# A change to a kernel

A Trainium2 kernel in Tile. Each change is traced through the code before it is run; then its result is given, and at the end why.

## The inputs

The reference program's inputs, by name, type and shape:

~~~text
L0_attn_x: float32 [8, 512, 128]
L0_attn_time_maa_x: float32 [1, 1, 128]
L0_attn_time_maa: float32 [4, 1, 1, 128]
L0_attn_time_maa_w1: float32 [128, 128]
L0_attn_time_maa_w2: float32 [4, 128, 32]
L0_attn_time_decay: float32 [1, 1, 128]
L0_attn_time_decay_w1: float32 [64, 128]
L0_attn_time_decay_w2: float32 [128, 64]
L0_attn_time_aaaaa: float32 [1, 1, 128]
L0_attn_time_aaa_w1: float32 [16, 128]
L0_attn_time_aaa_w2: float32 [128, 16]
L0_attn_time_kkk_w1: float32 [16, 128]
L0_attn_time_kkk_w2: float32 [128, 16]
L0_attn_gate_w1: float32 [128, 128]
L0_attn_gate_w2: float32 [128, 128]
L0_attn_time_misc_a: float32 [1, 1, 128]
L0_attn_ma_w1: float32 [16, 128]
L0_attn_ma_w2: float32 [128, 16]
L0_attn_time_misc_k: float32 [1, 1, 128]
L0_attn_mk_w1: float32 [16, 128]
L0_attn_mk_w2: float32 [128, 16]
L0_attn_receptance: float32 [128, 128]
L0_attn_key_w: float32 [128, 128]
L0_attn_value: float32 [128, 128]
L0_attn_output: float32 [128, 128]
L0_attn_ln_w: float32 [128]
L0_attn_ln_b: float32 [128]
L0_attn_time_faaaa: float32 [128]
L0_ffn_Wr: float32 [48, 128]
L0_ffn_W1: float32 [48, 4, 128, 128]
L0_ffn_b1: float32 [48, 4, 128]
L0_ffn_W2: float32 [48, 4, 128, 32]
L0_ffn_b2: float32 [48, 4, 32]
L1_attn_Wq: float32 [256, 128]
L1_attn_Wk: float32 [256, 128]
L1_attn_Wv: float32 [128, 128]
L1_attn_Wo: float32 [128, 128]
L1_ffn_Wg: float32 [128, 8]
L1_ffn_W1: float32 [8, 128, 512]
L1_ffn_b1: float32 [8, 512]
L1_ffn_W2: float32 [8, 512, 128]
L1_ffn_b2: float32 [8, 128]
L2_attn_qkv_w: float32 [128, 384]
L2_attn_qkv_b: float32 [384]
L2_attn_out_w: float32 [128, 128]
L2_attn_out_b: float32 [128]
L2_attn_g_attn: float32 [128]
L2_attn_b_attn: float32 [128]
L2_attn_g1: float32 [128]
L2_attn_b1: float32 [128]
L2_attn_g2: float32 [128]
L2_attn_b2: float32 [128]
L2_attn_w_ctx: float32 [128, 128]
L2_attn_w_x: float32 [128, 128]
L2_attn_b_inl: float32 [128]
L2_attn_ff_w1: float32 [128, 512]
L2_attn_ff_b1: float32 [512]
L2_attn_ff_w2: float32 [512, 128]
L2_attn_ff_b2: float32 [128]
L2_ffn_w1_w: float32 [512, 128]
L2_ffn_w1_s: float32 [512]
L2_ffn_w2_w: float32 [512, 128]
L2_ffn_w2_s: float32 [512]
L2_ffn_h1_w: float32 [512, 512]
L2_ffn_h1_s: float32 [512]
L2_ffn_h2_w: float32 [512, 512]
L2_ffn_h2_s: float32 [512]
L2_ffn_w3_w: float32 [128, 512]
L2_ffn_w3_s: float32 [128]
L3_attn_W_in: float32 [128, 812]
L3_attn_W_out: float32 [256, 128]
L3_attn_dt_bias: float32 [4]
L3_attn_B_bias: float32 [4, 128]
L3_attn_C_bias: float32 [4, 128]
L3_attn_B_norm_w: float32 [128]
L3_attn_C_norm_w: float32 [128]
L3_attn_D: float32 [4]
L3_ffn_Wq: float32 [128, 128]
L3_ffn_Wk: float32 [128, 128]
L3_ffn_Wv: float32 [128, 128]
L3_ffn_Wo: float32 [128, 128]
L3_ffn_Wff: float32 [128, 128]
~~~

## The kernel

This version passes the check below. Parts that the changes do not touch are left out, as marked.

~~~python
from contextlib import ExitStack, contextmanager
from itertools import chain
import numpy as np
import concourse.bass as bass
import concourse.tile as tile
from concourse import mybir
from concourse.masks import make_identity
F32 = mybir.dt.float32
BF16 = mybir.dt.bfloat16
I32 = mybir.dt.int32
U32 = mybir.dt.uint32
AF = mybir.ActivationFunctionType
ALU = mybir.AluOpType
AX = mybir.AxisListType
PSUM = bass.MemoryType.PSUM
DRAM = bass.MemoryType.DRAM
P = 128
B = 8
T = 512
C = 128
N = B * T
NT = N // P
JT = T // P
H = 16
LAG = 2
# ... lines 26 to 29 left out
class Pack:
    def __init__(self):
        self.parts, self.at, self.n = [], {}, 0
    def add(self, name, a, row=0):
        assert a.ndim == 2 and row + a.shape[0] <= P
        self.parts.append((a, row, self.n))
        self.at[name] = (row, a.shape[0], self.n, a.shape[1])
        self.n += a.shape[1]
    def array(self):
        out = np.zeros((P, self.n), np.float32)
        for a, row, col in self.parts:
            out[row : row + a.shape[0], col : col + a.shape[1]] = a
        return out
class Consts:
    def __init__(self, tile_, at):
        self.t, self.at = tile_, at
    def __getitem__(self, name):
        row, rows, col, cols = self.at[name]
# ... lines 48 to 52 left out
def bc(ap, axis, n):
    a = ap.unsqueeze(axis)
    shape = list(a.shape)
    shape[axis] = n
    return a.to_broadcast(shape)
class Kern:
    def __init__(self, ctx, tc):
        self.ctx, self.tc, self.nc = ctx, tc, tc.nc
        nc = self.nc
        self.pers = ctx.enter_context(tc.tile_pool(name="pers", bufs=1))
        self.ps = None
        self.dram = ctx.enter_context(tc.tile_pool(name="dram", bufs=1, space=DRAM))
# ... lines 65 to 67 left out
        nc.gpsimd.memset(self.ones, 1.0)
# ... lines 69 to 75 stand in the diff
    def psum(self, tag, shape):
        pool, bufs = self.ps
        return pool.tile(list(shape), F32, tag=tag, name=tag, bufs=bufs[tag])
    def pa(self, shape=(P, 512)):
        return self.psum("pa", shape)
    def pf(self, shape=(P, 512)):
        return self.psum("pf", shape)
    def pu(self, n):
        return self.psum("pu", (P, n, 512))
    def evac(self, out, in_):
        self.n_evac += 1
        if self.n_evac % 2:
            self.nc.scalar.copy(out, in_)
        else:
            self.nc.vector.tensor_copy(out, in_)
    def load_consts(self, pool, ap, at, name):
        t = pool.tile([P, ap.shape[1]], F32, name=name)
        self.nc.sync.dma_start(t, ap)
        return Consts(t, at)
# ... lines 95 to 122 left out
    def to_features(self, src, dst, nt=NT, scale=None, bias=None):
        nc = self.nc
        for g in range(0, nt, 4):
# ... lines 126 to 130 left out
            if scale is not None:
# ... lines 132 to 134 left out
    def combine(self, pool, x, s, f_dram=None, f=None, x_dram=None):
        nc = self.nc
        G = 8
        for g in range(0, NT, G):
            sl = slice(g, g + G)
            if f_dram is not None:
# ... lines 141 to 148 left out
            if x_dram is not None:
# ... lines 150 to 152 left out
    def causal(self, a, n=None, src=None):
        pattern = [[1, P]] if n is None else [[0, n], [1, P]]
        self.nc.gpsimd.affine_select(
            a, a if src is None else src, pattern, ALU.is_ge, 0.0, base=0, channel_multiplier=-1
        )
    def score(self, kT, qT, g, i0, n_heads, c0, m, q0, pu, stop=True):
        for i in range(n_heads):
            r = slice((i0 + i) * 32, (i0 + i) * 32 + 32)
            self.nc.tensor.matmul(
                pu[:, i, 0:m], kT[r, g, c0 : c0 + P], qT[r, g, q0 : q0 + m], start=True, stop=stop
            )
    def weigh(self, po, va, at_, i0, n_heads, q0, first, last):
        m = T - q0
        for i in range(n_heads):
            o = slice((i0 + i) * 32, (i0 + i) * 32 + 32)
            self.nc.tensor.matmul(
                po[o, q0:], va[:, i, :], at_[:, i, 0:m], start=first, stop=last
            )
    def normalize(self, pool, out, po, count=None, more=None):
        nc = self.nc
        oT = pool.tile([P, T], F32, name="oT_n")
        self.evac(oT, po)
        ps = self.pf((P, JT, P))
        for qt in range(JT):
            nc.tensor.transpose(ps[:, qt, :], oT[:, qt * P : (qt + 1) * P], self.ident)
# ... lines 178 to 180 left out
        if count is None:
# ... lines 182 to 191 left out
        bufs = [pool.tile([P, JT, H, 32], F32, name=f"{name}{i}") for i in range(2)]
# ... lines 193 to 197 left out
    def project(self, pool, src, w, out, bias=None):
# ... lines 199 to 201 left out
        ps = self.pf((P, JT, C))
        for i in range(JT):
            if bias is not None:
                nc.tensor.matmul(ps[:, i, :], self.ones[0:1, :], bias, start=True, stop=False)
            nc.tensor.matmul(ps[:, i, :], sT[:, i * P : (i + 1) * P], w, start=bias is None, stop=True)
        self.evac(out, ps)
        return sT
    def zero_dram(self, pool, d, z=None):
        if z is None:
# ... lines 211 to 217 left out
def pack0(i):
# ... lines 219 to 252 left out
    for n in ("ln_w", "ln_b", "time_faaaa"):
        p.add(n, np.tile(g(n).reshape(H, 8), (B, 1)))
# ... lines 255 to 263 left out
    return p.at, big
def layer0(k, x, A, at):
    nc, tc = k.nc, k.tc
    x_tok = A["x"].rearrange("(j p) c -> p j c", p=P)
    xn_d = k.dram.tile([N, C], F32, name="xn0_d")
# ... lines 269 to 275 stand in the diff
        nc.gpsimd.memset(xT[:, :, 0:1], 0.0)
# ... lines 277 to 292 left out
        def front(jt):
            G = fp.tile([P, B, C], F32, name="Gt", bufs=2)
            F = {n: fp.tile([P, B, C], F32, name=n) for n in ("Rt", "EWt", "Kt", "Vt", "KNt", "Bt")}
            t0 = jt * P
            for hf in range(2):
                bs = slice(hf * 4, hf * 4 + 4)
                cur, prev = xT[:, bs, t0 + 1 : t0 + P + 1], xT[:, bs, t0 : t0 + P]
                ht = lambda nm, sh=(P, 4, C): hp.tile(list(sh), F32, name=nm)
# ... lines 301 to 308 left out
                for f in range(4):
# ... lines 310 to 312 left out
                    t.append(ht(f"xf{f}"))
# ... lines 314 to 352 left out
                nc.scalar.copy(G[:, bs, :], ps)
                ps = tokens((cur, own[:, 0]), (trg, own[:, 0]))
                nc.scalar.copy(F["Rt"][:, bs, :], ps)
                ps = tokens((cur, own[:, 3]), (tv_, own[:, 3]))
                nc.scalar.copy(F["Vt"][:, bs, :], ps)
# ... lines 358 to 374 left out
                nc.vector.scalar_tensor_tensor(yb, yb, 0.5, mk_, ALU.add, ALU.mult)
# ... lines 376 to 382 stand in the diff
            k.layernorm(tp, xn, xn, k.eps5)
# ... lines 384 to 390 left out
            for b in range(B):
                k.to_features(xn[:, b * JT : (b + 1) * JT, :], xT[:, b, 1:], nt=JT)
            HB = B // 2
            lg = tp1.tile([P, HB * T], F32, name="lg0")
# ... lines 395 to 402 left out
            best = tp1.tile([P, 2, CAP0], F32, name="best0")
            at_ = tp1.tile([P, CAP0], U32, name="at0")
# ... lines 405 to 414 left out
            tv = tp1.tile([P, 2, P], F32, name="tv0")
# ... lines 416 to 420 left out
            other = tp1.tile([P, 2, 2, E0], F32, name="other0")
            nc.vector.tensor_copy(other, ps)
            ge = tp1.tile([P, E0], F32, name="ge0")
            nc.vector.tensor_tensor(ge, tv[:, 0, 0:E0], other[:, 0, 0, :], ALU.is_ge)
            nc.vector.tensor_scalar(other[:, 0, 1, :], other[:, 0, 1, :], float(HB * T), None, ALU.add)
            d = tp1.tile([P, E0], F32, name="diff0")
# ... lines 427 to 438 left out
        ep = pool("l0e", 2)
        bp = pool("l0b", 1)
        up = pool("l0u", 2)
        def experts(ne=2):
            w1s, w2s, xgTs, hTs, pys, yTs = {}, {}, {}, {}, {}, {}
            def gather(e0):
# ... lines 445 to 453 left out
                for i in range(ne):
                    xg = ep.tile([P, C], F32, name="xg0", bufs=3)
# ... lines 456 to 460 left out
                xgT = ep.tile([P, ne, P], F32, name="xgT0")
                nc.scalar.copy(xgT, pt)
                for i in range(ne):
                    w1s[e0 + i], w2s[e0 + i], xgTs[e0 + i] = w1[:, i], w2[:, i], xgT[:, i, :]
            def hidden(e):
                ph = k.pf((P, 4, P))
                w1, xgT = w1s.pop(e), xgTs.pop(e)
                for s_ in range(4):
                    nc.tensor.matmul(ph[:, s_, :], w1[:, s_, :], xgT, start=True, stop=True)
                hT = hTs[e] = ep.tile([P, 4, P], F32, name="hT0")
# ... lines 471 to 474 left out
            def output(e):
                py = pys[e] = k.pf((P, 2, P))
                hT, w2 = hTs.pop(e), w2s.pop(e)
# ... lines 478 to 481 left out
                yT = yTs[e] = ep.tile([P, P], F32, name="yT0")
                nc.scalar.activation(yT, py[:, 0, :], AF.Identity, bias=cn["b2"][:, e : e + 1])
            def add(e):
                py = pys.pop(e)
                nc.tensor.transpose(py[:, 1, :], yTs.pop(e), k.ident)
                ys = ep.tile([P, C], F32, name="ys0")
# ... lines 488 to 503 left out
        def back(G, F):
# ... lines 505 to 522 left out
            work = lambda: hp.tile([P, 3, 4, C], F32, name="sg").rearrange("p a b c -> p (a b c)")[:, 0 : P * 8]
# ... lines 524 to 554 left out
        ready = back(*first)
        for jt in range(JT):
            G, KE, BK, Vs, Rs, bonus, kr = ready
            if jt + 1 < JT:
                ready = back(*front(jt + 1))
            Y = bp.tile([P, P, 8], F32, name="Y")
            yp = Y.rearrange("p (t s) v -> p t s v", s=2)
            for o in range(0, HT, SH):
# ... lines 563 to 577 left out
                for _ in range(2):
                    next(side, None)
# ... lines 580 to 614 left out
            t3 = fp.tile([P, B, C], F32, name="EWt").rearrange("p b (h n) -> p (b h) n", n=8)
# ... lines 616 to 631 left out
            YT = fp.tile([P, B, C], F32, name="Rt")
            oTs = fp.tile([P, B, P], F32, name="Kt")
# ... lines 634 to 640 left out
            for b0 in range(0, B, 4):
                oT = oTs[:, b0 : b0 + 4, :]
# ... lines 643 to 645 left out
                nc.scalar.copy(oT, ps)
                ps = k.pa((P, 4, C))
                for i in range(4):
                    nc.tensor.matmul(ps[:, i, :], oT[:, i, :], cn["output"], start=True, stop=True)
                if jt < JT - 1:
                    nc.scalar.copy(s_v[:, b0 : b0 + 4, jt, :], ps)
# ... lines 652 to 655 left out
def heads32(w, n):
    out = np.zeros((w.shape[0], 4, 4, 32), np.float32)
    out[:, :, :, :n] = w.reshape(w.shape[0], 4, 4, n)
    return out.reshape(w.shape[0], 4 * P)
def pack1(i):
# ... lines 661 to 665 left out
    p.add("Wo", g("Wo").T)
# ... lines 667 to 679 left out
    return p.at, big
# ... lines 681 to 687 stand in the diff
            nc.tensor.matmul(ps[:, j, :], xT[:, j * P : (j + 1) * P], cn["Wg"], start=True, stop=True)
# ... lines 689 to 694 left out
        for bit in range(29, -1, -1):
            cand = pool2.tile([P, E1], I32, name="cand")
# ... lines 697 to 702 left out
            keep = pool2.tile([P, E1], I32, name="keep")
# ... lines 704 to 726 left out
        ps = k.pa()
# ... lines 728 to 754 left out
        for e0 in range(0, E1, 4):
            es = slice(e0, e0 + 4)
            R = pool2.tile([P, 4, NT, 4, 8], F32, name="R", bufs=1)
            nc.gpsimd.memset(R, 0.0)
            oh = pool2.tile([P, 4, NT, 8], F32, name="oh", bufs=1)
# ... lines 760 to 767 left out
            for j0 in range(0, NT, J):
                for j in range(j0, j0 + J):
                    ol = pool2.tile([P, 4, P], F32, name="ol", bufs=J)
# ... lines 771 to 777 left out
            slots = pool2.tile([P, P], F32, name="slots")
            nc.scalar.copy(slots, acc)
# ... lines 780 to 785 left out
class Layer1:
    def __init__(self, k, cp, x, A, at):
# ... lines 788 to 791 left out
        self.cn = k.load_consts(cp, A["c1"], at, "c1")
# ... lines 793 to 801 left out
# ... lines 802 to 808 stand in the diff
# ... lines 809 to 813 left out
    def pools(self, pool):
        self.qp, self.sp, self.yp = pool("l1q", 2), pool("l1s", LAG + 2), pool("l1y", 2)
# ... lines 816 to 818 left out
    def choice_and_experts(self):
        k, nc, cn, A = self.k, self.k.nc, self.cn, self.A
# ... lines 821 to 827 stand in the diff
                w2 = wp.tile([P, 4, C], F32, name="w2_1")
                nc.sync.dma_start(w2.rearrange("p f c -> p (f c)"), A["w2_1"][:, e * 4 * C : (e + 1) * 4 * C])
                xg = ep.tile([P, 8, C], F32, name="xg1")
# ... lines 831 to 838 left out
                xgT = ep.tile([P, 2, 512], F32, name="xgT1")
# ... lines 840 to 846 left out
                for hf in range(2):
                    hT.append(ep.tile([P, 4, 512], F32, name="hT1"))
# ... lines 849 to 855 left out
                ys = ep.tile([P, 8, C], F32, name="ys1", bufs=1)
# ... lines 857 to 875 left out
    def begin(self, b):
        k, nc, cn, qp, xT = self.k, self.k.nc, self.cn, self.qp, self.xT
        q = self.q[b] = {}
        tk = slice(b * T, (b + 1) * T)
        q["qT"] = qp.tile([P, 4, T], F32, name="qT1")
        q["kT"] = qp.tile([P, 2, T], F32, name="kT1")
        for t in range(2):
            ts = slice(t * P, (t + 1) * P)
            ps = k.pa()
            nc.tensor.matmul(ps, cn["Wk"][:, ts], xT[:, tk], start=True, stop=True)
            k.evac(q["kT"][:, t, :], ps)
            yield
            ps = k.pa()
            nc.tensor.matmul(ps, cn["Wq"][:, ts], xT[:, tk], start=True, stop=True)
            for v in range(2):
                own = cn["own"][:, v : v + 1]
                if v:
                    nc.vector.tensor_scalar(q["qT"][:, 2 * t + v, :], ps, own, None, ALU.mult)
                else:
                    nc.scalar.activation(q["qT"][:, 2 * t + v, :], ps, AF.Copy, scale=own)
            yield
        V = qp.tile([P, JT, C], F32, name="V1", bufs=1)
        ps = k.pa((P, JT, C))
        for j in range(JT):
            t0 = (b * JT + j) * P
            nc.tensor.matmul(ps[:, j, :], xT[:, t0 : t0 + P], cn["Wv"], start=True, stop=True)
        nc.vector.tensor_copy(V, ps)
        nc.gpsimd.tensor_copy(
            self.by_head(self.va2[b % 2])[:, :, :, 0:8], V.rearrange("p j (h d) -> p j h d", d=8)
        )
        yield
        ps = k.pa((P, JT, C))
        nc.tensor.matmul(ps, k.half_causal, V, start=True, stop=False)
        for j in range(JT - 1):
            nc.tensor.matmul(
                ps[:, j + 1 :, :], k.half, bc(V[:, j, :], 1, JT - 1 - j), start=False, stop=(j == JT - 2)
            )
        q["hb"] = qp.tile([P, JT, C], F32, name="hb1")
        k.evac(q["hb"], ps)
        q["yb"] = self.yp.tile([P, JT, C], F32, name="yb1")
        yield
# ... lines 917 to 938 left out
    def sums(self, b, g, kc, at_):
# ... lines 940 to 950 left out
        if kc == JT - 1:
            q["oT"] = self.yp.tile([P, T], F32, name="oT1")
            k.evac(q["oT"], po)
    def group(self, b, g):
        k, nc, cn, yp, q = self.k, self.k.nc, self.cn, self.yp, self.q[b]
        oT = q["oT"]
        ps = k.pa((P, JT, P))
        for qt in range(JT):
            nc.tensor.transpose(ps[:, qt, :], oT[:, qt * P : (qt + 1) * P], k.ident)
        v = ps.rearrange("p t (h d) -> p t h d", d=32)
        of = lambda a: a.rearrange("p t (a i v d) -> p t a i v d", a=2, i=4, v=2)[:, :, g // 2, :, g % 2, :]
# ... lines 962 to 973 left out
        ps = k.pa((P, JT, C))
        for j in range(JT):
            nc.tensor.matmul(ps[:, j, :], sT[:, j * P : (j + 1) * P], cn["Wo"], start=True, stop=True)
        k.evac(self.s[:, b * JT : (b + 1) * JT, :], ps)
        yield
def layer1(k, x, A, at):
# ... lines 980 to 989 stand in the diff
            pass
        side = L.choice_and_experts()
        held = {}
        front = back = iter(())
        for u in range(len(units) + LAG):
            if u < len(units):
                b, g, kc = units[u]
                held[u] = L.weights(b, g, kc)
                if (g, kc) == (1, 0) and b + 1 < B:
                    front = L.begin(b + 1)
            next(side, None)
            next(front, None)
            if u >= LAG:
                wb, wg, wk = units[u - LAG]
                L.sums(wb, wg, wk, held.pop(u - LAG))
            next(back, None)
            if u >= LAG and wk == JT - 1:
                back = chain(back, L.group(wb, wg))
        for _ in chain(back, side):
            pass
        work.close()
        k.combine(pool("l1z", 2), x, L.s, f_dram=L.f_d)
FF2 = 512
ITERS = 8
def strips2(w):
    out = np.zeros((w.shape[0], 2, 4, 32), np.float32)
    out[:, :, :, :16] = w.reshape(w.shape[0], 2, 4, 16)
    return out.reshape(w.shape[0], 2 * P)
def pack2(i):
# ... lines 1019 to 1035 left out
    bk = bk.copy()
# ... lines 1037 to 1053 left out
    for n in ("h1", "h2", "w3"):
        m = f(n + "_w").T
        q.add(n, m.reshape(4, P, m.shape[1]).transpose(1, 0, 2).reshape(P, -1))
# ... lines 1057 to 1059 left out
    return (p.at, q.at), {"c2": p.array(), "f2": q.array()}
class BySequence:
# ... lines 1062 to 1070 left out
    def power(self, v):
        r = self.sp2.tile(list(v.shape), F32, name="rs")
        self.k.nc.gpsimd.tensor_tensor(r, v, self.k.minus_half.to_broadcast(list(v.shape)), ALU.pow)
# ... lines 1074 to 1085 left out
class Layer2(BySequence):
# ... lines 1087 to 1093 stand in the diff
        self.half_s = cp.tile([P, 4], F32, name="half_s")
        nc.vector.tensor_scalar(self.half_s, fn["w1_s"], 0.5, None, ALU.mult)
        self.both_s = cp.tile([P, 4], F32, name="both_s")
        nc.vector.tensor_tensor(self.both_s, self.half_s, fn["w2_s"], ALU.mult)
# ... lines 1098 to 1110 left out
        self.tp = pool("t", 2)
        self.ep = pool("e", LAG + 2)
# ... lines 1113 to 1116 left out
    def begin(self, b):
        k, nc, cn, tp = self.k, self.k.nc, self.cn, self.tp
# ... lines 1119 to 1156 left out
        ps = k.pa((P, JT, C))
# ... lines 1158 to 1166 left out
    def ffn(self, b):
        k, nc, fn, tp = self.k, self.k.nc, self.fn, self.tp
# ... lines 1169 to 1171 left out
        for o in range(4):
            os = slice(o * P, (o + 1) * P)
            p1, p2 = k.pa(), k.pa()
            nc.tensor.matmul(p1, fn["w1"][:, os], q["xT"], start=True, stop=True)
            nc.tensor.matmul(p2, fn["w2"][:, os], q["xT"], start=True, stop=True)
# ... lines 1177 to 1182 left out
        for n in ("h1", "h2"):
            src, hA = hA, hid()
            for o in range(4):
                ps = k.psum("ph", (P, T))
                for i in range(4):
# ... lines 1188 to 1190 left out
                    nc.tensor.matmul(ps, fn[n][:, c0 : c0 + P], src[:, i, :], start=(i == 0), stop=(i == 3))
                nc.scalar.activation(hA[:, o, :], ps, AF.Gelu, scale=fn[n + "_s"][:, o : o + 1])
# ... lines 1193 to 1204 left out
    def strip_scores(self, a, b, g, c0, m, q0, pu, i0, stop=True):
# ... lines 1206 to 1224 left out
        ps = k.pa((P, JT, P))
        for qt in range(JT):
# ... lines 1227 to 1242 left out
    def sums(self, b, g, kc, at_):
        k, nc, cn, tp, q = self.k, self.k.nc, self.cn, self.tp, self.q[b]
# ... lines 1245 to 1254 left out
        if kc == JT - 1:
            q["oT"] = tp.tile([P, T], F32, name="oT2")
            k.evac(q["oT"], po)
    def group(self, b, g):
        k, nc, cn, tp, q = self.k, self.k.nc, self.cn, self.tp, self.q[b]
        oT = q["oT"]
        ps = k.pa((P, JT, P))
        for qt in range(JT):
# ... lines 1263 to 1274 left out
        ps = k.pa((P, JT, C))
# ... lines 1276 to 1278 left out
        ps = k.pa()
        nc.tensor.matmul(ps, cn["out_w"], sT, start=True, stop=True)
        ctx = tp.tile([P, T], F32, name="ctx2", bufs=1)
        nc.scalar.activation(ctx, ps, AF.Identity, bias=self.out_bc, scale=100.0)
        yield 2.25
        ps = k.pa()
        nc.tensor.matmul(ps, cn["w_ctx"], ctx, start=True, stop=True)
        q["ctx"] = tp.tile([P, T], F32, name="cw2")
# ... lines 1287 to 1289 left out
        k, nc, cn, tp, q = self.k, self.k.nc, self.cn, self.tp, self.q.pop(b)
# ... lines 1291 to 1302 left out
            nc.vector.tensor_tensor(u, ps, q["ctx"], ALU.add)
# ... lines 1304 to 1311 left out
        ps = k.pa((P, JT, P))
# ... lines 1313 to 1347 left out
def layer2(k, x, A, at):
    with ExitStack() as ctx:
        ctx.enter_context(k.banks("l2p", pu=2, pf=1, pa=2, ph=1))
        L = Layer2(k, ctx, x, A, at)
        units = [(b, g, kc) for b in range(B) for g in range(4) for kc in range(JT)]
        held = {}
        ctx.enter_context(k.tc.manual_schedule(engines={mybir.EngineType.PE}))
        for _ in L.begin(0):
            pass
        U = 4 * JT
        PAIR = 2 * JT
        AHEAD = PAIR + 1
        def maxima(u):
            b, g, n = units[u]
            L.maxima(b, g, (n - 1) % JT)
        first = L.ffn(0)
        for u in range(AHEAD):
            maxima(u)
            next(first, None)
        L.put_maxima(0, 0)
        for _ in first:
            pass
        front = groups = rest = iter(())
        credit = 0.0
        def fill(u, second):
            nonlocal credit
            wide = 1.5 - u % JT
            share = (2.4 + 0.6 * wide, 2.4 - 0.6 * wide)[second] if u >= U else 1.8
            share += 0.3 - 0.6 * second
            passes = next(groups, None)
            if passes is None:
                passes = 0.0 if second and u % 2 == 0 else next(rest, 0.0)
            credit = min(credit, share) + share - passes
            while credit > 0.0:
                passes = next(front, None)
                if passes is None:
                    break
                credit -= passes
        for u in range(len(units) + LAG):
            b, n = divmod(u, U)
            if u < len(units):
                held[u] = L.weights(*units[u])
                if u % PAIR == PAIR - 1 and u + 1 < len(units):
                    L.put_maxima(units[u + 1][0], units[u + 1][1] // 2)
            fill(u, False)
            if u + AHEAD < len(units):
                maxima(u + AHEAD)
            fill(u, True)
            if u >= LAG:
                wb, g, kc = units[u - LAG]
                L.sums(wb, g, kc, held.pop(u - LAG))
                if kc == JT - 1:
                    groups = chain(groups, L.group(wb, g))
                    if g == 3:
                        rest = chain(rest, L.rest(wb))
            if n == LAG - 1 and b + 1 < B:
                front = chain(L.begin(b + 1), front, L.ffn(b + 1))
        for _ in chain(groups, rest):
            next(front, None)
HM, HP = 4, 64
NA = 32
# ... lines 1409 to 1411 left out
def pack3(i):
# ... lines 1413 to 1433 left out
    for v in range(4):
        for s in range(4):
            mask[s * 32 + v * 8 : s * 32 + v * 8 + 8, v] = 1.0
            wo[v, s, 0:8] = f("Wo")[(4 * s + v) * 8 : (4 * s + v) * 8 + 8]
    q.add("own", mask)
    q.add("Wo", wo.reshape(4, P, C).transpose(1, 0, 2).reshape(P, 4 * C))
    return (p.at, q.at), {"c3": p.array(), "f3": q.array()}
def softplus(nc, pool, x):
    shape = list(x.shape)
    tl = lambda name: pool.tile(shape, F32, name=name)
# ... lines 1444 to 1448 left out
    nc.vector.reciprocal(z, z)
# ... lines 1450 to 1459 stand in the diff
class Layer3:
    def __init__(self, k, ctx, x, A, at, out):
        self.k, self.x, self.out = k, x, out
        nc, tc = k.nc, k.tc
        self.pool = lambda name, bufs=1: ctx.enter_context(tc.tile_pool(name="l3" + name, bufs=bufs))
        cp = self.pool("c")
        self.cn = k.load_consts(cp, A["c3"], at[0], "c3")
        self.fn = k.load_consts(cp, A["f3"], at[1], "f3")
        cn = self.cn
# ... lines 1469 to 1472 left out
        ps = k.pa()
# ... lines 1474 to 1482 left out
        nc.vector.tensor_scalar(self.own, self.fn["own"], float(C) ** -0.5, None, ALU.mult)
# ... lines 1484 to 1487 left out
        self.tp = self.pool("t", 2)
        self.ap = self.pool("a", 1)
        self.mp = self.pool("m", 2)
        self.ep = self.pool("e", LAG + 2)
# ... lines 1492 to 1496 left out
    def root(self, sq, n, eps, of, floor=False):
# ... lines 1498 to 1507 left out
    def turned(self, src, dst, copy):
        k = self.k
        ps = k.pa((P, JT, P))
        for i in range(JT):
            k.nc.tensor.transpose(ps[:, i, :], src[:, i, :], k.ident)
        copy(dst, ps.rearrange("p a b -> p (a b)"))
    def begin(self, b):
        k, nc, cn, fn, tp = self.k, self.k.nc, self.cn, self.fn, self.tp
        x = self.x[:, b * JT : (b + 1) * JT, :]
        xn = tp.tile([P, JT, C], F32, name="xn3", bufs=1)
        s1 = self.sp2.tile([P, JT], F32, name="s1")
        nc.vector.tensor_reduce(s1, x, AX.X, ALU.add)
        nc.vector.tensor_scalar(s1, s1, 1.0 / C, None, ALU.mult)
        nc.vector.tensor_tensor(xn, x, bc(s1, 2, C), ALU.subtract)
        sq = self.squares(xn, JT, "_b")
        yield 1.6
        r = self.root(sq, JT, 1e-5, "_b")
# ... lines 1525 to 1535 stand in the diff
        q["kT"] = tp.tile([P, T], F32, name="kT3")
        q["V"] = tp.tile([P, JT, C], F32, name="V3")
# ... lines 1538 to 1544 stand in the diff
            if v % 2:
# ... lines 1546 to 1552 stand in the diff
        nc.scalar.copy(q["V"], ps)
        q["oT"] = tp.tile([P, 4, T], F32, name="oT3", bufs=1)
# ... lines 1555 to 1563 stand in the diff
        par = sm("par3", JT, NPAR + 4 + 2 * HM)
        raw = ap.tile([P, JT, 2, C], F32, name="raw3")
        for jt in range(JT):
# ... lines 1567 to 1570 left out
            nc.tensor.matmul(ps[:, c0 + 4 : c0 + 4 + 2 * HM], xT[:, o], self.wm, start=True, stop=True)
# ... lines 1572 to 1578 stand in the diff
        sq = self.squares(raw.rearrange("p j a n -> p (j a) n"), 2 * JT, "_p")
        sp = sm("sp3", 2, JT, HM)
        dt, a = sp[:, 0], sp[:, 1]
# ... lines 1582 to 1588 stand in the diff
        nc.vector.tensor_tensor(ad, bc(par[:, :, 12:44], 2, HM), bc(dt, 3, NA), ALU.mult)
# ... lines 1590 to 1592 left out
        nc.vector.tensor_tensor(v["adt"], a, dt, ALU.mult)
# ... lines 1594 to 1600 stand in the diff
        for n, tri in enumerate((k.upto, k.above, k.ones)):
# ... lines 1602 to 1610 left out
        for jt in range(JT):
            for w in range(2):
                nc.vector.scalar_tensor_tensor(
# ... lines 1614 to 1625 stand in the diff
        nc.vector.tensor_tensor(kqd, meet[:, :, 0, :], meet[:, :, 1, :], ALU.add)
        nc.vector.tensor_tensor(kqd, kqd, bc(dot, 2, HM), ALU.add)
# ... lines 1628 to 1634 stand in the diff
        for j in range(JT - 1):
# ... lines 1636 to 1640 left out
        nc.vector.tensor_scalar(n, theta, 1.0 / (2.0 * np.pi), ROUND, ALU.mult, ALU.add)
# ... lines 1642 to 1648 stand in the diff
        nc.vector.tensor_scalar(t, t, lim, -lim, ALU.min, ALU.max)
        sin, cos = (tp.tile([P, JT, HM, NA], F32, name=nm) for nm in ("sin3", "cos3"))
        of = lambda a: a.rearrange("p j h n -> p (j h n)")
# ... lines 1652 to 1655 left out
        nc.vector.tensor_scalar(of(cos), n, -2.0, 1.0, ALU.mult, ALU.add)
        q.update(v=v, BC=BC, sin=sin, cos=cos, state=None)
        yield 0.4
    def mixer(self, b, jt):
        k, nc, cn, mp, q = self.k, self.k.nc, self.cn, self.mp, self.q[b]
        v, xT = q["v"], q["xT"]
        tl = lambda name, *shape: mp.tile([P, *shape], F32, name=name)
        one = lambda name, *shape: mp.tile([P, *shape], F32, name=name, bufs=1)
        ps = k.pa()
# ... lines 1665 to 1668 left out
        nc.scalar.copy(zx, ps)
# ... lines 1670 to 1675 left out
        sn, cs = (bc(q[n][:, jt], 1, 2) for n in ("sin", "cos"))
        x1, x2 = kq[:, :, :, 0:NA], kq[:, :, :, NA : 2 * NA]
# ... lines 1678 to 1687 stand in the diff
                ps[:, h, :], v["adt"][:, jt, h : h + 1].to_broadcast([P, P]), k.upto, start=True, stop=True
            )
        E = one("E3", HM, P)
# ... lines 1691 to 1696 left out
        nc.gpsimd.tensor_tensor(y, xv, bc(v["coef"][:, jt, :], 2, HP), ALU.mult)
# ... lines 1698 to 1712 stand in the diff
        nc.vector.tensor_tensor(E, E, ps, ALU.mult)
        state = q["state"]
        if jt < JT - 1:
# ... lines 1716 to 1719 left out
            if state is None:
                nc.vector.tensor_copy(new, ph)
            else:
                nc.vector.tensor_tensor(new, state, bc(v["eall"][:, jt, :], 2, HP), ALU.mult)
# ... lines 1724 to 1730 stand in the diff
        if state is not None:
# ... lines 1732 to 1734 left out
        if state is not None:
            inter = one("inter3", HM, HP)
            nc.vector.tensor_tensor(inter, py[:, 1], bc(v["ein"][:, jt, :], 2, HP), ALU.mult)
            nc.vector.tensor_tensor(y, y, inter, ALU.add)
# ... lines 1739 to 1745 stand in the diff
        for w in range(2):
            nc.tensor.transpose(ps[:, w, :], yf[:, w * P : (w + 1) * P], k.ident)
        nc.scalar.copy(q["yT"][:, :, jt, :], ps)
# ... lines 1749 to 1755 stand in the diff
                nc.tensor.matmul(
# ... lines 1757 to 1759 left out
        nc.scalar.copy(q["s"], ps)
        yield 0.0
    def scores(self, b, u):
        k, nc, q = self.k, self.k.nc, self.q[b]
        g, kc = divmod(u, JT)
        E = self.ep.tile([P, 4, T], F32, name="at3")
        sm, nm = (self.ep.tile([P, 4], F32, name=n) for n in ("sm3", "nm3"))
        q["held"][u] = E, sm
        pus = [k.psum("pu", (P, T)) for _ in range(4)]
        for n, pu in enumerate(pus):
            r = slice(n * 32, n * 32 + 32)
            nc.tensor.matmul(pu, q["kT"][r, kc * P : (kc + 1) * P], q["qT"][r, g, :], start=True, stop=True)
        for n, pu in enumerate(pus):
            nc.vector.tensor_reduce(nm[:, n : n + 1], pu, AX.X, ALU.max, negate=True)
# ... lines 1774 to 1781 stand in the diff
        va = self.va2[b % 2]
        _, sm = q["held"][u]
# ... lines 1784 to 1786 left out
    def weigh(self, b, u):
        k, nc, q = self.k, self.k.nc, self.q[b]
        g, kc = divmod(u, JT)
        va = self.va2[b % 2]
        E, _ = q["held"].pop(u)
# ... lines 1792 to 1794 left out
        for i in range(4):
            c0 = (4 * i + g) * 8
            nc.tensor.matmul(
                po[i * 32 : i * 32 + 32, :], va[:, kc, c0 : c0 + 32], E[:, i, :], start=(kc == 0), stop=(kc == JT - 1)
# ... lines 1799 to 1815 stand in the diff
        yield 0.9
        nc.vector.tensor_tensor(z, z, bc(r, 2, C), ALU.mult)
# ... lines 1818 to 1824 stand in the diff
        for jt in range(JT):
            nc.tensor.matmul(ps[:, jt, :], zT[:, jt * P : (jt + 1) * P], fn["Wff"], start=True, stop=True)
        nc.scalar.copy(f, ps)
# ... lines 1828 to 1834 left out
        while "s" not in q:
# ... lines 1836 to 1845 left out
def layer3(k, x, A, at):
    with ExitStack() as ctx:
        ctx.enter_context(k.banks("l3p", pu=4, pf=1, pa=3))
        L = Layer3(k, ctx, x, A, at, k.out)
# ... lines 1850 to 1899 stand in the diff
# ... lines 1900 to 1930 left out
    k.above = k.pers.tile([P, P], F32, name="above")
# ... lines 1932 to 1936 left out
def blocks(tc, out, A, ats):
    with ExitStack() as ctx:
        k = Kern(ctx, tc)
# ... lines 1940 to 1942 left out
        for layer, at in zip(LAYERS, ats):
            layer(k, x, A, at)
def kernel(**inputs):
    import concourse.bacc as bacc
    from concourse.bass_utils import run_bass_kernel_spmd
    nc = bacc.Bacc("TRN2", target_bir_lowering=False, num_devices=1)
    arrays, A, ats = {}, {}, []
    def give(name, a):
        a = np.ascontiguousarray(a)
        arrays[f"in_{name}_dram"] = a
        A[name] = nc.dram_tensor(
            f"in_{name}_dram", a.shape, mybir.dt.from_np(a.dtype), kind="ExternalInput"
        ).ap()
    give("x", np.asarray(inputs["L0_attn_x"]).reshape(N, C))
    for pack in PACKS:
        at, big = pack(inputs)
        ats.append(at)
# ... lines 1960 to 1965 left out
    return r.results[0]["out_0_dram"].reshape(B, T, C)
~~~

## The check

Each version is built for the chip and then run in the instruction-level simulator with its race detector on. The run must end, and the outputs must be finite and agree with the reference within bounds. A version can fail by a data race, a semaphore race, a deadlock, NaN or inf, wrong values, a read of memory that it has not written, or a refusal by the build. The simulator fills memory that was never written with NaN and refuses most reads of bytes that still belong to an earlier tile. Tile gives a tile its slot at its first write; tiles of one tag take their slots in the order in which the code first writes them, while other ready work may be reordered; a deadlock over slots is found when the kernel is built.

## Change 1, to the kernel above

~~~diff
--- before.py
+++ after.py
@@ -69,7 +69,7 @@
         self.n_evac = 0
     @contextmanager
     def banks(self, name, **bufs):
-        with self.tc.tile_pool(name=name, bufs=1, space=PSUM) as pool:
+        with self.tc.tile_pool(name=name, bufs=1, reuse_waits="tile", space=PSUM) as pool:
             old, self.ps = self.ps, (pool, bufs)
             yield
             self.ps = old
@@ -269,7 +269,7 @@
     f_d = k.dram.tile([N, C], F32, name="f0_d")
     with ExitStack() as ctx:
         ctx.enter_context(k.banks("l0p", pa=5, pf=3))
-        pool = lambda name, bufs=1, **kw: ctx.enter_context(tc.tile_pool(name=name, bufs=bufs, **kw))
+        pool = lambda name, bufs=1, **kw: ctx.enter_context(tc.tile_pool(name=name, bufs=bufs, reuse_waits="tile", **kw))
         cp = pool("l0c")
         cn = k.load_consts(cp, A["c0"], at, "c0")
         xT = cp.tile([P, B, T + 1], F32, name="xT0")
@@ -376,7 +376,7 @@
                 nc.scalar.activation(t1, yb, AF.Exp, scale=-1.0)
                 nc.vector.tensor_tensor(F["Kt"][:, bs, :], a_, t1, ALU.mult)
             return G, F
-        with tc.tile_pool(name="l0a", bufs=2) as tp, tc.tile_pool(name="l0a1", bufs=1) as tp1:
+        with tc.tile_pool(name="l0a", bufs=2, reuse_waits="tile") as tp, tc.tile_pool(name="l0a1", bufs=1, reuse_waits="tile") as tp1:
             xn = tp1.tile([P, NT, C], F32, name="xn0")
             for g in range(0, NT, 8):
                 nc.sync.dma_start(xn[:, g : g + 8, :], x_tok[:, g : g + 8, :])
@@ -681,7 +681,7 @@
 def choose1(k, cn, xT, idx, gate):
     nc, tc = k.nc, k.tc
     M = E1 * NT
-    with tc.tile_pool(name="ch", bufs=1) as pool, tc.tile_pool(name="ch2", bufs=2) as pool2:
+    with tc.tile_pool(name="ch", bufs=1, reuse_waits="tile") as pool, tc.tile_pool(name="ch2", bufs=2, reuse_waits="tile") as pool2:
         tl = lambda name, shape, dt=F32: pool.tile([P, *shape], dt, name=name)
         ps = k.pa((P, NT, E1))
         for j in range(NT):
@@ -802,7 +802,7 @@
         nc.gpsimd.memset(self.ceiling, float(np.finfo(np.float32).max))
         k.causal(self.ceiling)
         self.sending = False
-        with tc.tile_pool(name="l1a", bufs=2) as tp, tc.tile_pool(name="l1a1", bufs=1) as tp1:
+        with tc.tile_pool(name="l1a", bufs=2, reuse_waits="tile") as tp, tc.tile_pool(name="l1a1", bufs=1, reuse_waits="tile") as tp1:
             xn = tp1.tile([P, NT, C], F32, name="xn1")
             k.layernorm(tp, x, xn, k.eps5)
             for g in range(0, NT, 8):
@@ -821,7 +821,7 @@
         idx, gate = self.idx, self.gate
         yield from choose1(k, cn, self.xT, idx, gate)
         self.sending = True
-        with k.tc.tile_pool(name="l1w", bufs=2) as wp, k.tc.tile_pool(name="l1e", bufs=2) as ep:
+        with k.tc.tile_pool(name="l1w", bufs=2, reuse_waits="tile") as wp, k.tc.tile_pool(name="l1e", bufs=2, reuse_waits="tile") as ep:
             for e in range(E1):
                 w1 = wp.tile([P, FF1], F32, name="w1_1")
                 nc.sync.dma_start(w1, A["w1_1"][:, e * FF1 : (e + 1) * FF1])
@@ -980,10 +980,10 @@
     nc, tc = k.nc, k.tc
     with ExitStack() as ctx:
         ctx.enter_context(k.banks("l1p", pu=2, pf=1, pa=3))
-        pool = lambda name, bufs=1: ctx.enter_context(tc.tile_pool(name=name, bufs=bufs))
+        pool = lambda name, bufs=1: ctx.enter_context(tc.tile_pool(name=name, bufs=bufs, reuse_waits="tile"))
         L = Layer1(k, pool("l1c"), x, A, at)
         work = ExitStack()
-        L.pools(lambda name, bufs: work.enter_context(tc.tile_pool(name=name, bufs=bufs)))
+        L.pools(lambda name, bufs: work.enter_context(tc.tile_pool(name=name, bufs=bufs, reuse_waits="tile")))
         work.enter_context(tc.manual_schedule(engines={mybir.EngineType.PE}))
         units = [(b, g, kc) for b in range(B) for g in range(4) for kc in range(JT)]
         for _ in L.begin(0):
@@ -1087,7 +1087,7 @@
     def __init__(self, k, ctx, x, A, at):
         self.k, self.x = k, x
         nc, tc = k.nc, k.tc
-        pool = lambda name, bufs=1: ctx.enter_context(tc.tile_pool(name="l2" + name, bufs=bufs))
+        pool = lambda name, bufs=1: ctx.enter_context(tc.tile_pool(name="l2" + name, bufs=bufs, reuse_waits="tile"))
         cp = pool("c")
         self.cn = cn = k.load_consts(cp, A["c2"], at[0], "c2")
         self.fn = fn = k.load_consts(cp, A["f2"], at[1], "f2")
@@ -1450,10 +1450,10 @@
     nc.vector.tensor_tensor(z, z, e, ALU.mult)
     nc.vector.tensor_tensor(q, z, z, ALU.mult)
     nc.vector.tensor_scalar(p, q, 1.0 / 17, None, ALU.mult)
-    yield 1.1
+    yield 1.1, True
     for n in range(15, 1, -2):
         nc.vector.scalar_tensor_tensor(p, p, 1.0 / n, q, ALU.add, ALU.mult)
-    yield 1.4
+    yield 1.4, True
     nc.vector.scalar_tensor_tensor(p, p, 1.0, z, ALU.add, ALU.mult)
     nc.vector.tensor_scalar(x, x, 0.0, None, ALU.max)
     nc.vector.scalar_tensor_tensor(x, p, 2.0, x, ALU.mult, ALU.add)
@@ -1525,11 +1525,9 @@
         yield 0.9
         nc.vector.tensor_tensor(xn, xn, bc(r, 2, C), ALU.mult)
         yield 0.7
-        yield 0.0
         xT = tp.tile([P, T + 1], F32, name="xT3")
         nc.gpsimd.memset(xT[:, T:], 0.0)
         self.turned(xn, xT[:, 0:T], nc.scalar.copy)
-        yield 0.0
         yield 0.0
         q = self.q[b] = {"xT": xT}
         q["qT"] = tp.tile([P, 4, T], F32, name="qT3")
@@ -1538,7 +1536,7 @@
         ps = k.pa()
         nc.tensor.matmul(ps, fn["Wk"], xT[:, 0:T], start=True, stop=True)
         nc.scalar.copy(q["kT"], ps)
-        yield 0.0
+        yield 0.0, True
         ps = k.pa()
         nc.tensor.matmul(ps, fn["Wq"], xT[:, 0:T], start=True, stop=True)
         for v in range(4):
@@ -1546,7 +1544,7 @@
                 nc.vector.tensor_scalar(q["qT"][:, v, :], ps, self.own[:, v : v + 1], None, ALU.mult)
             else:
                 nc.scalar.activation(q["qT"][:, v, :], ps, AF.Copy, scale=self.own[:, v : v + 1])
-        yield 1.5
+        yield 1.5, True
         ps = k.pa((P, JT, C))
         for jt in range(JT):
             nc.tensor.matmul(ps[:, jt, :], xT[:, jt * P : (jt + 1) * P], fn["Wv"], start=True, stop=True)
@@ -1555,9 +1553,9 @@
         q["held"], q["po"] = {}, {}
         q["ready"] = True
         yield 0.0
-        yield from self.parameters(q)
-    def parameters(self, q):
+    def parameters(self, b):
         k, nc, cn, tp, ap = self.k, self.k.nc, self.cn, self.tp, self.ap
+        q = self.q[b]
         xT = q["xT"]
         flat = lambda a: a.rearrange("p a b -> p (a b)")
         sm = lambda name, *shape: self.sp2.tile([P, *shape], F32, name=name)
@@ -1572,7 +1570,7 @@
             nc.tensor.matmul(ps[:, c0 : c0 + 4], xT[:, jt * P + 1 : (jt + 1) * P + 1], cn["trap"], start=True, stop=True)
             nc.scalar.copy(raw[:, jt].rearrange("p a n -> p (a n)"), ps[:, 0:256])
             nc.vector.tensor_copy(par[:, jt, :], ps[:, 256 : c0 + 4 + 2 * HM])
-            yield 0.25
+            yield 0.25, jt < JT - 1
         beta = sm("beta3", 2, JT, HM)
         nc.scalar.activation(beta[:, 0], par[:, :, 8:12], AF.Tanh, scale=0.5)
         nc.scalar.activation(beta[:, 1], par[:, :, NPAR : NPAR + 4], AF.Tanh, scale=0.5)
@@ -1582,7 +1580,7 @@
         nc.vector.tensor_tensor(dt, par[:, :, 0:4], bc(cn["dt_bias"], 1, JT), ALU.add)
         nc.vector.tensor_copy(a, par[:, :, 4:8])
         yield from softplus(nc, self.sp2, sp.rearrange("p a b c -> p (a b c)"))
-        yield 0.5
+        yield 0.5, True
         nc.vector.tensor_scalar(beta[:, 0], beta[:, 0], 0.5, 0.5, ALU.mult, ALU.add)
         nc.vector.tensor_scalar(beta[:, 1], beta[:, 1], -0.5, 0.5, ALU.mult, ALU.add)
         ad = ap.tile([P, JT, HM, NA], F32, name="ad3")
@@ -1594,7 +1592,7 @@
         nc.vector.tensor_tensor(v["d"], dt, beta[:, 0], ALU.mult)
         nc.vector.tensor_tensor(v["coef"], dt, beta[:, 1], ALU.mult)
         nc.vector.tensor_tensor(v["c"], v["coef"], v["d"], ALU.add)
-        yield 1.6
+        yield 1.6, True
         r = self.root(sq, 2 * JT, 1e-5, "_p")
         yield 1.4
         ps = k.pa((P, 3, JT * HM))
@@ -1614,12 +1612,12 @@
                     BC[:, jt, w, :], raw[:, jt, w, :], rv[:, jt, w : w + 1], nw[:, w, :], ALU.mult, ALU.mult
                 )
             if jt % 2:
-                yield 1.4
+                yield 1.4, True
         prod = ap.tile([P, JT, C], F32, name="prod3")
         nc.vector.tensor_tensor(prod, BC[:, :, 0, :], BC[:, :, 1, :], ALU.mult)
         dot = sm("dot3", JT)
         nc.vector.tensor_reduce(dot, prod, AX.X, ALU.add)
-        yield 1.4
+        yield 1.4, True
         meet = par[:, :, NPAR + 4 :].rearrange("p j (a h) -> p j a h", a=2)
         nc.vector.tensor_tensor(meet, meet, bc(rv, 3, HM), ALU.mult)
         kqd = sm("kqd3", JT, HM)
@@ -1628,7 +1626,7 @@
         nc.vector.tensor_tensor(kqd, kqd, bc(self.bb, 1, JT), ALU.add)
         nc.vector.tensor_tensor(v["coef"], v["coef"], kqd, ALU.mult)
         nc.vector.tensor_tensor(v["coef"], bc(cn["D"], 1, JT), v["coef"], ALU.subtract)
-        yield 1.1
+        yield 1.1, True
         W = JT * HM * NA
         ps = k.pa((P, JT, HM * NA))
         nc.tensor.matmul(ps, k.upto, src, start=True, stop=False)
@@ -1642,7 +1640,7 @@
         nc.vector.tensor_scalar(n, n, -ROUND, None, ALU.add)
         t = ap.tile([P, W], F32, name="angle3")
         nc.vector.scalar_tensor_tensor(t, n, -TWO_PI[0], theta, ALU.mult, ALU.add)
-        yield 2.0
+        yield 2.0, True
         for part in TWO_PI[1:]:
             nc.vector.scalar_tensor_tensor(t, n, -part, t, ALU.mult, ALU.add)
         lim = 3.1415925
@@ -1678,10 +1676,8 @@
         t = [one(f"rope{i}", 2, HM, NA) for i in range(4)]
         for i, (a, r) in enumerate(((x1, cs), (x2, sn), (x1, sn), (x2, cs))):
             nc.vector.tensor_tensor(t[i], a, r, ALU.mult)
-        yield 1.9
         nc.vector.tensor_tensor(x1, t[0], t[1], ALU.subtract)
         nc.vector.tensor_tensor(x2, t[2], t[3], ALU.add)
-        yield 0.8
         ps = k.pa((P, HM, P))
         for h in range(HM):
             nc.tensor.matmul(
@@ -1698,15 +1694,14 @@
         if jt < JT - 1:
             xe = one("xe3", HM, HP)
             nc.gpsimd.tensor_tensor(xe, xv, bc(v["eout"][:, jt, :], 2, HP), ALU.mult)
-        yield 0.0
+        yield 2.7
         kqT = one("kqT3", 2, HM, C)
         for w in range(2):
             ps = k.pa((P, HM, P))
             for h in range(HM):
                 nc.tensor.transpose(ps[:, h, :], kq[:, w, h, :], k.ident)
             (nc.vector.tensor_copy if w else nc.scalar.copy)(kqT[:, w], ps)
-            yield 0.7 * w
-        yield 0.0
+        yield 0.7
         ps = k.pa((P, HM, P))
         for h in range(HM):
             nc.tensor.matmul(ps[:, h, :], kqT[:, 0, h, :], kqT[:, 1, h, :], start=True, stop=True)
@@ -1724,7 +1719,6 @@
                 nc.vector.tensor_tensor(new, new, ph, ALU.add)
             q["state"] = new
         yield 1.5
-        yield 0.0
         py = k.pa((P, 2, HM, HP))
         for h in range(HM):
             nc.tensor.matmul(py[:, 0, h, :], E[:, h, :], xc[:, h, :], start=True, stop=True)
@@ -1739,7 +1733,6 @@
         yf = y.rearrange("p h d -> p (h d)")
         nc.vector.tensor_tensor(yf, yf, z, ALU.mult)
         yield 1.7
-        yield 0.0
         if jt == 0:
             q["yT"] = self.tp.tile([P, 2, JT, P], F32, name="yT3", bufs=1)
         ps = k.pa((P, 2, P))
@@ -1749,7 +1742,7 @@
         yield 0.0
         if jt < JT - 1:
             return
-        q["s"] = self.tp.tile([P, JT, C], F32, name="s3", bufs=1)
+        q["s"] = self.tp.tile([P, JT, C], F32, name="s3")
         ps = k.pa((P, JT, C))
         for jt in range(JT):
             for w in range(2):
@@ -1774,8 +1767,6 @@
         for n, pu in enumerate(pus):
             w = slice(n, n + 1)
             nc.scalar.activation(E[:, n, :], pu, AF.Exp, bias=nm[:, w], accum_out=sm[:, w])
-            if n == 1:
-                yield
     def scale(self, b, u):
         k, nc, q = self.k, self.k.nc, self.q[b]
         g, kc = divmod(u, JT)
@@ -1799,17 +1790,22 @@
             )
         if kc == JT - 1:
             nc.scalar.copy(q["oT"][:, g, :], q["po"].pop(g))
+    def attended(self, b):
+        k, nc, fn, tp, q = self.k, self.k.nc, self.fn, self.tp, self.q[b]
+        z = q["z"] = tp.tile([P, JT, C], F32, name="zo3", bufs=1)
+        for q0 in (0, 2):
+            ps = k.pa((P, 2, C))
+            for qt in range(q0, q0 + 2):
+                for g in range(4):
+                    nc.tensor.matmul(
+                        ps[:, qt - q0, :], q["oT"][:, g, qt * P : (qt + 1) * P], fn["Wo"][:, g * C : (g + 1) * C],
+                        start=(g == 0), stop=(g == 3),
+                    )
+            nc.scalar.copy(z[:, q0 : q0 + 2, :], ps)
+            yield 0.0
     def end(self, b):
-        k, nc, cn, fn, tp, q = self.k, self.k.nc, self.cn, self.fn, self.tp, self.q.pop(b)
-        z = tp.tile([P, JT, C], F32, name="zo3", bufs=1)
-        ps = k.pa((P, JT, C))
-        for qt in range(JT):
-            for g in range(4):
-                nc.tensor.matmul(
-                    ps[:, qt, :], q["oT"][:, g, qt * P : (qt + 1) * P], fn["Wo"][:, g * C : (g + 1) * C],
-                    start=(g == 0), stop=(g == 3),
-                )
-        nc.scalar.copy(z, ps)
+        k, nc, fn, tp, q = self.k, self.k.nc, self.fn, self.tp, self.q.pop(b)
+        z = q["z"]
         sq = self.squares(z, JT, "_e")
         yield 0.0
         r = self.root(sq, JT, 1e-12, "_e", floor=True)
@@ -1818,7 +1814,6 @@
         yield 0.7
         zT = tp.tile([P, T], F32, name="zT3", bufs=1)
         self.turned(z, zT, nc.scalar.copy)
-        yield 0.0
         yield 0.0
         f = tp.tile([P, JT, C], F32, name="f3", bufs=1)
         ps = k.pa((P, JT, C))
@@ -1850,50 +1845,66 @@
         E = mybir.EngineType
         ctx.enter_context(k.tc.manual_schedule(engines={E.PE, E.DVE, E.Activation, E.Pool}))
         U = 4 * JT
-        SHARE = 1.75
-        EARLY, EVERY = 9, 3
-        at = lambda b, jt: max(b * U + jt * JT - 2, EARLY + EVERY * (b * JT + jt))
-        mixers, begins, ends = [], [L.begin(0)], []
-        while not L.q or "ready" not in L.q[0]:
-            next(begins[0])
-        credit = 0.0
+        SHARE = 3.1
+        BANKS = 4
+        EARLY, EVERY = 11, 3
+        at = lambda b, jt: max(b * U + jt * (JT if b < B - 1 else EVERY), EARLY + EVERY * (b * JT + jt))
+        mixers, ends, begins, parameters = [], [], [], [L.parameters(0)]
+        for _ in L.begin(0):
+            pass
+        credit, banks, pa = 0.0, 0, k.pa
+        def counted(*shape):
+            nonlocal banks
+            banks += 1
+            return pa(*shape)
         def fill():
-            nonlocal credit
-            credit = min(credit, SHARE) + SHARE
-            for works in (mixers, ends, begins):
-                for w in works[:1] if works is begins else list(works):
-                    if works is mixers or credit > 0.0:
+            nonlocal credit, banks
+            credit, banks = min(credit, SHARE) + SHARE, 0
+            for w in list(mixers):
+                cost = next(w, None)
+                if cost is None:
+                    mixers.remove(w)
+                else:
+                    credit -= cost
+            for works in (ends, begins, parameters):
+                for w in works[:1]:
+                    on = True
+                    while on and credit > 0.0 and banks < BANKS:
                         cost = next(w, None)
                         if cost is None:
                             works.remove(w)
-                        else:
-                            credit -= cost
-        for n in range(B * U + LAG + 1):
+                            break
+                        cost, on = cost if isinstance(cost, tuple) else (cost, False)
+                        credit -= cost
+        k.pa = counted
+        n = 0
+        while n < B * U + LAG + 3 or mixers or ends:
             for b in range(B):
                 for jt in range(JT):
                     if n == at(b, jt):
-                        for w in begins if "cos" not in L.q[b] else ():
-                            for _ in w:
+                        if "cos" not in L.q[b]:
+                            for _ in parameters.pop(0):
                                 pass
-                            begins.remove(w)
-                            break
                         mixers.append(L.mixer(b, jt))
-                if b and n == max((b - 1) * U, at(b - 2, JT - 1) + 4 if b > 1 else 0):
+                if b and n == max((b - 1) * U, at(b - 2, JT - 1) + 2 if b > 1 else 0):
                     begins.append(L.begin(b))
-                if n == max((b + 1) * U + LAG, at(b, JT - 1) + 1):
+                if b and n == b * U - 1:
+                    for _ in begins.pop(0) if begins else ():
+                        pass
+                    parameters.append(L.parameters(b))
+                if n == (b + 1) * U + LAG:
+                    mixers.append(L.attended(b))
+                if n == (b + 1) * U + LAG + 2:
                     ends.append(L.end(b))
-                    next(ends[-1])
-            scores = L.scores(*divmod(n, U)) if n < B * U else iter(())
-            next(scores, None)
-            fill()
-            next(scores, None)
+            if n < B * U:
+                L.scores(*divmod(n, U))
             if LAG <= n < B * U + LAG:
                 L.weigh(*divmod(n - LAG, U))
             if 1 <= n <= B * U:
                 L.scale(*divmod(n - 1, U))
             fill()
-        while mixers or ends:
-            fill()
+            n += 1
+        k.pa = pa
 def setup(k):
     nc = k.nc
     k.eps5 = k.eps_tile(1e-5, "eps5")
~~~

### Trace

**Step 1. Hunks in order.**
- `banks` and the pools of layers 0, 1 and 2 (including `choose1`, `l0a`, `l1a`, `l1w`) gain `reuse_waits="tile"`. This touches all PSUM tags and those layers' SBUF tags, but not layer 3's `self.pool`.
- `softplus`, `begin` and parameter yields become pairs such as `yield 1.1, True`, and some empty yields go.
- `parameters(self, b)` becomes its own generator and reads `self.q[b]`.
- `mixer` loses yields: segments now end at 0.0, 2.7, 0.7, 1.5, 1.7, 0.0, and a further 0.0 for jt=3. `s3` goes from one slot to the pool's two.
- `scores` loses its yield.
- `attended` is new: the `Wo` matmuls in two halves through `pa`, written to `q["z"]` (`zo3`, one slot). `end` takes `q["z"]`.
- The driver has one `fill` per unit, a bank counter around `k.pa`, new start times and a new drain condition.

**Step 2. Python of the driver.** Does each call receive what it expects? With its only yield gone, `scores` is a plain function, and `L.scores(*divmod(n, U))` runs it whole. `counted(*shape)` forwards to the saved `pa`; `k.pa = counted` shadows the method on the instance and is restored at the end. The mixers loop does `credit -= cost` on numbers only: the printed mixer and `attended` yields are floats. Pairs come from `begin`, `parameters` and `softplus`, which `isinstance(cost, tuple)` unpacks; the forced loops `for _ in` ignore the values.

**Step 3. Start times.** `at(b, jt) = max(16b + 4jt, 11 + 3(4b + jt))` for b<7.
- b=0: 11, 14, 17, 20.
- b=1: 23, 26, 29, 32.
- b=2: 35, 38, 41, 44.
- b=3: 48, 52, 56, 60.
- b=7: 112, 115, 118, 121.

Consecutive mixers are never closer than 3. `begin(b)` is queued at 0 for b=1, 22 for b=2, 34 for b=3, 48 for b=4. It is forced to its end at 16b-1, that is 15, 31, 47, 63. `parameters(b)` is appended there and forced at `at(b, 0)` if `"cos"` is missing.

Can `parameters.pop(0)` take the wrong generator? For b=3, p3 is appended at 47 and wanted at 48. p2 was appended at 31 and completed at 35 at the latest, so p3 is in front. For b=0, nothing else is appended before 15, and p0 is wanted at 11. The pop is right.

**Step 4. Are q entries present when used?** `scores` for b=1 first runs at n=16; `begin(1)` is complete at 15, including `q["held"], q["po"] = {}, {}`. `end(0)` is queued at 16+2+2=20 and pops `q[0]`. Mixer (0,3) also starts at 20 and reads `self.q[b]` at its first resume. In `fill`, `for w in list(mixers)` precedes the loop over `ends`, so the mixer binds `q` first. For b=1 the last mixer starts at 32 and the pop is no sooner than 36. `attended(0)` starts at 18, before the pop, and sets `q["z"]`.

**Step 5. Mixer slots.** PE, DVE, ACT and Pool are under manual schedule, so a one-slot tile rewritten in code before its old reader could block an engine. Take a mixer started at n: segment 1 at n, 2 at n+1, 3 at n+2, 4 at n+3, 5 at n+4, 6 at n+5. The next begins at n+3.
- `E3` is written in segment 2 and last read by `E[:, h, :]` in segment 5. In the fill at n+4 the older mixer comes first in the list, so its segment 5 is written before the newer segment 2.
- `kqT3`: last printed read in segment 4 at n+3, rewritten at n+5.
- `xe3`: printed write in segment 2; its consuming line is left out.
- `inter3`: used only inside segment 5.
- `y` is read by the transposes of segment 6 at n+5, after the newer mixer's Pool write at n+4, so it needs two slots. Its allocation is left out. The old driver stepped twice per unit: the old fourth step of the next mixer (n+4) also preceded the older twelfth (n+5). The overlap therefore existed before; the line itself is unseen.

`yT3`: (0,3) has its segment 7 read at 26; mixer (1,0) first writes it in segment 6 at 28. The closest later pair is also at least two units apart, so that closes.

**Step 6. Tiles shared between sequences.**
- `xT3`, two slots: `begin(2)` from 22 reuses sequence 0's slot, last read by segment 1 of (0,3) at 20. `begin(3)` from 34 follows (1,3) at 32.
- `qT3`, `kT3`: `begin(b)` starts no earlier than 16(b-1), after the last scores of b-2 at 16(b-1)-1.
- `V3`: `scale` runs at n-1, so sequence b-2's last `scale` is issued at 16(b-1), ahead of the `fill`, and `V3` is written several steps later.
- `sin3`, `cos3`: p2 writes sequence 0's slot from 31 on; mixer (0,3) ended by 26.
- `oT3`, one slot: sequence 1 first writes it at weigh unit 3, n=16+3+2=21. `attended(0)` reads at 18 and 19. Sequence 0's last write is at n=17, before them.

**Step 7. `zo3`, one slot.** `attended(1)` writes it at 34. Do all reads by `end(0)` come before? The printed reads are the squares, the multiply by `r` and the transposes in `turned`, about four steps of `end`. Each `fill` gives `end` at most one step, when `credit > 0.0 and banks < BANKS`. A mixer costs 2.7+0.7+1.5+1.7=6.6 per three units against 9.3 of credit.

Starting from -1 before n=20:
- n=20: 2.1-1.5, first step; parameters may then drive credit to about -1.4.
- n=21: 1.7-4.4, no step.
- n=22: 0.4-0.7, no step.
- n=23: 2.8-1.5, second step.
- n=24: negative.
- n=25: about 0.6-0.7, no step; n=26: banks are 4, no step; n=27: third step; n=28: fourth step.

Banks are 2+1=3 at n+3, 1+1=2 at n+4 and 1+2=3 at n+5, below 4; at n=26 three mixers take 1+2+1=4. `z` is free about six units before 34. Later sequences have the same 14-unit gap.

**Step 8. PSUM.** Is a `pa` tile held over a yield? In `attended`, each half is four matmuls per column block and then `nc.scalar.copy(z[:, q0 : q0 + 2, :], ps)` before the yield. `(P, 2, C)` is 1 KiB, inside one 2 KiB bank. The two groups are sequential, so the second `start` clears bits only after the first sum is complete, and the Trainium skill's PSUM page says data survives such a clear. In the merged mixer segments the printed `ps` uses end in their segment. With readers written before the fourth allocation, three slots rotate without a cycle.

**Step 9. Drain.** `end(7)` is queued at 132 and the loop condition holds while n<133, then while `mixers or ends`. `attended(7)` starts at 130 after weigh 127 at 129. `s` for b=7 appears at 127, so the wait `while "s" not in q` has its value before `end(7)`.

**Step 10. `reuse_waits="tile"` and space.** This trace does not go into what the argument does. The printed edits give it consistently to pool constructors and alter no access; a fault there would rest on unknown builder behaviour. `s3` grows by 4·128·4 = 2 KiB per partition; the layer's total cannot be formed.

**Step 11. Weighing.** No printed line breaks an order or leaves bytes unwritten. The riskiest new access is `attended`'s write of single-slot `zo3` beside a credit-driven `end`; the 14-unit gap from `if n == (b + 1) * U + LAG + 2:` closes it. What remains is a slot deadlock through an unseen allocation or the new pool argument. The forecast is a pass.

Verdict before the run: it passes the check (chance of passing: 75 in 100).

### Result

The version passed the check. It also gave the right result on a Trainium2 chip.

## Why change 1 passed

A near version deadlocked:

~~~text
DeadlockException: Deadlock detected!
Tile oT3_19598 (needed by I-20083, InstTensorCopy from kernel.py::1792) is waiting for a slot of tag 'oT3' (without tag= or offset=, a tile's tag is its name) of pool 'l3t' (bufs=1); all of that tag's slots are held by oT3_18171.
Tile pf_20122 (needed by I-20123, InstMatmult from kernel.py::1788) is waiting for a slot of tag 'pf' (without tag= or offset=, a tile's tag is its name) of pool 'l3p' (bufs=1); all of that tag's slots are held by pf_19797.
[cut]
~~~

From that version to this one:

~~~diff
--- before.py
+++ after.py
@@ -1743,5 +1743,5 @@
         if jt < JT - 1:
             return
-        q["s"] = self.tp.tile([P, JT, C], F32, name="s3", bufs=1)
+        q["s"] = self.tp.tile([P, JT, C], F32, name="s3")
         ps = k.pa((P, JT, C))
         for jt in range(JT):
@@ -1791,7 +1791,7 @@
         if kc == JT - 1:
             nc.scalar.copy(q["oT"][:, g, :], q["po"].pop(g))
-    def end(self, b):
-        k, nc, cn, fn, tp, q = self.k, self.k.nc, self.cn, self.fn, self.tp, self.q.pop(b)
-        z = tp.tile([P, JT, C], F32, name="zo3", bufs=1)
+    def attended(self, b):
+        k, nc, fn, tp, q = self.k, self.k.nc, self.fn, self.tp, self.q[b]
+        z = q["z"] = tp.tile([P, JT, C], F32, name="zo3", bufs=1)
         for q0 in (0, 2):
             ps = k.pa((P, 2, C))
@@ -1803,6 +1803,8 @@
                     )
             nc.scalar.copy(z[:, q0 : q0 + 2, :], ps)
-            if q0 == 0:
-                yield 0.0
+            yield 0.0
+    def end(self, b):
+        k, nc, fn, tp, q = self.k, self.k.nc, self.fn, self.tp, self.q.pop(b)
+        z = q["z"]
         sq = self.squares(z, JT, "_e")
         yield 0.0
@@ -1845,5 +1847,5 @@
         U = 4 * JT
         SHARE = 3.1
-        BANKS = 3
+        BANKS = 4
         EARLY, EVERY = 11, 3
         at = lambda b, jt: max(b * U + jt * (JT if b < B - 1 else EVERY), EARLY + EVERY * (b * JT + jt))
@@ -1877,5 +1879,5 @@
         k.pa = counted
         n = 0
-        while n < B * U + LAG + 1 or mixers or ends:
+        while n < B * U + LAG + 3 or mixers or ends:
             for b in range(B):
                 for jt in range(JT):
@@ -1891,7 +1893,8 @@
                         pass
                     parameters.append(L.parameters(b))
-                if n == max((b + 1) * U + LAG, at(b, JT - 1) + 1):
+                if n == (b + 1) * U + LAG:
+                    mixers.append(L.attended(b))
+                if n == (b + 1) * U + LAG + 2:
                     ends.append(L.end(b))
-                    next(ends[-1])
             if n < B * U:
                 L.scores(*divmod(n, U))
~~~

The risky place is `oT3`, a tag with one slot. Sequence b+1 first writes it in `weigh`, at n=16(b+1)+5, by `nc.scalar.copy(q["oT"][:, g, :], q["po"].pop(g))`. No `Wo` matmul of sequence b may stand behind work that waits for that write.

The new code ensures it. `mixers.append(L.attended(b))` at `(b + 1) * U + LAG` puts the reads in a list that `fill` steps without regard to credit or banks: for b=0 at n=18 and 19, before 21.

The near version queued `end(0)` at max(18, 21)=21. `next(ends[-1])` issued only the first half; the second waited for `fill`, after `weigh`. For b=0 the mixers begun at 17 and 20 take 1+1=2 banks in that fill, so the second half was not held back there; for b=1, queued at 34, `fill` steps only `works[:1]`, where `end(0)` still stands, and at n=37 the mixers take 1+2=3 banks, so `banks < BANKS` with `BANKS = 3` is false. Then `weigh` at n=38 opens a new `po`.

The message fits: the copy I-20083 waits for `oT3`, and matmul I-20123 waits for `pf`, which that copy must free. The second-half matmuls stand behind it on PE. By the driver's steps this is b=1; the message gives no sequence.

The rule, from the build's message and the slot rule of the check: under manual order, a one-slot tile's last reader must not be queued behind work that waits for its rewriting.

The trace in hindsight. The forecast was right. Step 6 holds the deciding check: it put the first `oT3` write of sequence 1 at 21 and the `attended(0)` reads at 18 and 19, and the unit of those reads is what the near version had otherwise. Step 11 misjudged the risk: it named `zo3` the riskiest access, while the near version deadlocked over `oT3`. Step 7 rests on a guessed starting credit of -1, and step 5 on left-out lines for `xe3` and the slots of `y`; its last read of `kqT3` in segment 4 holds for the printed lines only, since the lines that fill `py[:, 1]` in segment 5 are left out. Step 10 left the effect of `reuse_waits="tile"` and the space for a second `s3` open. The result settles the build doubts: no slot deadlock, and `s3` fits. The chip result agrees.

To carry over. When work is moved between a credit-limited list and an unconditional one under a manual schedule, compare the unit of each single-slot tile's last read with the unit of its next first write, including the case where the credit or bank limit skips a step.
